# A change to a kernel

A Trainium2 kernel in raw Bass. Each change is traced through the code before it is run; then its result is given, and at the end why.

## The inputs

From the reference program:

~~~python
kernel_name = 'mk_hybrid_d1_jaxref_r8_6378d1'
~~~

The reference program's inputs, by name, type and shape:

~~~text
L0_attn_a_x: float32 [2, 1024, 512]
L0_attn_a_bv_q: float32 [4, 128]
L0_attn_a_bv_k: float32 [4, 128]
L0_attn_a_bv_v: float32 [4, 128]
L0_attn_b_Wqkv: float32 [512, 544]
L0_attn_b_Wo: float32 [512, 512]
L0_ffn_weight: float32 [512, 512]
L0_ffn_bias: float32 [512]
L0_ffn_gate_w: float32 [8, 512]
L0_ffn_in_channel_scale: float32 [8, 512]
L0_ffn_out_channel_scale: float32 [8, 512]
~~~

## The kernel

This version passes the check below. Parts that the changes do not touch are left out, as marked.

~~~python
from contextlib import ExitStack
import numpy as np
import concourse.bass as bass
import concourse.mybir as mybir
F32 = mybir.dt.float32
F32R = mybir.dt.float32r
BF16 = mybir.dt.bfloat16
ALU = mybir.AluOpType
ACT = mybir.ActivationFunctionType
AX = mybir.AxisListType
B, T, D = 2, 1024, 512
P = 128
NT = T // P
KT = D // P
CH = 512
NC = T // CH
TPC = CH // P
HA = 4
HB, DH = 32, 16
HP = P // 2
G = HB // 2
GQ = 4
QR = 32
E = 8
EPS = 1e-5
NEG = -1e30
R_SLOPE, R_OFF, R_MAX = 3 * DH, 3 * DH + 2, 3 * DH + 4
R_VALUE = R_SLOPE
NFIX = HP - R_SLOPE
NQS = 3
RS = 64
NPAIR = 3
NPB = 6
WORK = 2 * HA * T + 4 * TPC * CH + KT * CH
NKST = sum(2 * P * (a + 1) for a in range(NT // 2))
LEAD = 4
MAX_RATE = 3
THIRD_BEHIND = 1
MOVE_BEHIND = 4
TAIL_AT = 52
KEYS_AT = 3
GROUP_ORDER = ("exp", "max", "pv", "exp", "max")
LAG = 2
def plan():
    units, events, count = [], [], {"act": 0, "dve": 0}
    def unit(who, kind, *args):
        count[who] += 1
        units.append(dict(kind=kind, args=args, who=who, order=count[who], k=len(units), slot=len(units) % NPAIR))
        events.append(("unit", units[-1]))
    def step(kind, *args):
        events.append((kind,) + args)
    def norm(b, l, c, stats=TPC):
        for t in range(TPC * (c + 1) - stats, TPC * (c + 1)):
            step("stats", b, l, t)
        step("norm", b, l, c)
    def turn(b, l, c):
        for t in range(TPC * c, TPC * (c + 1), 2):
            unit("act", "turn", b, l, t)
    def outs(b, f, *tiles):
        for t in tiles:
            unit("dve", "out", b, f, t)
            if f == 1 and t % 2 == 1:
                step("store", b, t - 1)
    def head(b):
        norm(b, 0, 0)
        turn(b, 0, 0)
        step("qT", b, 0)
    def sigs(b, m):
        for i in range(0, TPC * (m // HA + 1), 2):
            unit("act", "sig", b, m, i)
    def attn_a(b, first, last, *between):
        between = list(between)
        for m in range(first, last):
            c = m // HA
            for i in range(0, TPC * (c + 1), 2):
                unit("act", "sig", b, m, i)
                if between:
                    between.pop(0)()
            if m >= 1:
                step("weigh", b, m - 1)
# ... lines 81 to 89 left out
    for b in range(B):
# ... lines 91 to 93 left out
        else:
            step("weigh", b, 2)
            norm(b, 0, 1)
            step("va", b, 1)
        turn(b, 0, 1)
        step("qT", b, 1)
        if b == 0:
            unit("dve", "wT", 0, 0)
            unit("dve", "wT", 0, 1)
            step("halves")
        attn_a(b, HA, HA + 1)
        norm(b, 1, 0)
        attn_a(b, HA + 1, HA + 2)
        turn(b, 1, 0)
        unit("dve", "logits", b, 0, 0)
        attn_a(b, HA + 2, HA + 3, lambda: step("soft", b, 0, 0), lambda: unit("act", "rT", b, 0, 0),
               lambda: unit("dve", "ins", b, 0, 0, 0), lambda: unit("dve", "ins", b, 0, 0, 1))
        attn_a(b, HA + 3, NC * HA, *[lambda t=t: outs(b, 0, t) for t in range(TPC)])
        norm(b, 2, 0)
# ... lines 113 to 132 left out
        def softmax(e):
            if e[0] == "unit":
                unit("act" if e[1] in ("exp", "tt") else "dve", e[1], b, *e[2:])
                if e[1] == "mt" and e[2] == THIRD_BEHIND:
                    step("stack", b, 2)
                if e[1] == "mt" and e[2] == MOVE_BEHIND:
                    step("stack", b, 3)
            else:
                step(e[0], b, *e[1:])
# ... lines 142 to 188 left out
    at, room_left = len(groups), 0
    first = []
    for qt in reversed(range(NT)):
# ... lines 192 to 203 left out
    for n, (qt, half, kt) in enumerate(groups):
# ... lines 205 to 221 left out
def after(qt, half, kt):
    if kt < qt:
        return []
    return [("late", 1, ("unit", "ot", qt, half))] + ([("late", 2, ("unit", "tt", qt)), ("late", 3, ("unit", "wo", qt))] if half == 1 else [])
# ... lines 226 to 238 left out
def build(nc, x_in, bv_q, bv_k, bv_v, wqkv_in, wo_in, w_in, bias_in, gate_in, ics_in, ocs_in, cq_in, ramp_in, out):
    units, events = plan()
    with ExitStack() as ctx:
        def sb(name, shape, dt=F32):
            return ctx.enter_context(nc.sbuf_tensor(name, shape, dt))
        def psum(name, shape, dt=F32):
            return ctx.enter_context(nc.psum_tensor(name, shape, dt))
        def sem(name):
            return ctx.enter_context(nc.semaphore(name))
# ... lines 248 to 251 left out
        with nc.sbuf_tensor("xn", [P, NT, D], F32) as xn:
            pass
        qT_hi = sb("qT_hi", [P, NC, KT, CH], F32R)
        with nc.sbuf_tensor("work", [P, WORK], F32) as work:
            pass
        with nc.sbuf_tensor("before_early", [P, WORK - KT * CH], F32):
            with nc.sbuf_tensor("q_early", [P, KT, CH], F32R) as q_early:
                pass
        qT_lo = [q_early, h_lo]
        qs = sb("qs", [P, NQS, G, 2 * P], F32R)
        pb = sb("pb", [P, NPB, 2, CH])
        with nc.sbuf_tensor("signs", [P, 2, KT, D], F32) as signs:
            pass
        kst_all = sb("kst_all", [P, 2, NKST], F32R)
        qs_words = qs[:, :, :, :].bitcast(F32)
        wqkv = sb("wqkv", [P, KT, HB * DH + 2 * DH])
        wk = sb("wk", [P, KT, 2, HP])
        wo = sb("wo", [P, KT, D])
        wT = sb("wT", [P, KT, D], F32R)
        narrow = sb("narrow", [P, T + 2 * D], F32R)
        rT = narrow[0:RS, 0:T]
        scales = narrow[0:RS, T:T + 2 * D].rearrange("r (a n) -> r a n", a=2)
        gateT = sb("gateT", [P, KT, E])
        bias_bc = sb("bias_bc", [P, D])
        vbc = sb("vbc", [P, D])
        wqk = sb("wqk", [P, HA])
        cq = narrow[P - 4 * NFIX:P, :].rearrange("r (g q) -> r g q", q=P)
        ramp = sb("ramp", [P, T])
        alpha = sb("alpha", [HA, 3])
        alpham = sb("alpham", [HA, 3])
        ones1 = sb("ones1", [1, P])
        ident = sb("ident", [P, P])
        identb = sb("identb", [P, P], BF16)
        negtri = sb("negtri", [P, P], BF16)
        negtriT = sb("negtriT", [P, P], BF16)
        neghalf = sb("neghalf", [P, NT])
        key_scale = sb("key_scale", [P, 2])
        st = sb("st", [P, NT, 6])
        mv = sb("mv", [P, NT, 2])
        ve = sb("ve", [P, NT])
        rstd = sb("rstd", [P, NT])
        lmax = sb("lmax", [P, NT])
        lsub = sb("lsub", [P, NT, E])
        lexp = sb("lexp", [P, NT, E])
        lsum = sb("lsum", [P, NT])
# ... lines 297 to 306 left out
        NQS_WORDS = G * 2 * P
        assert NQS_WORDS == HA * T == 2 * TPC * CH
        def area(at, *shape):
            n = int(np.prod(shape))
            names = "abcd"[:len(shape)]
            v = work[:, at:at + n]
            if len(shape) > 1:
                v = v.rearrange(f"p ({' '.join(names)}) -> p {' '.join(names)}", **dict(zip(names[1:], shape[1:])))
            return v
# ... lines 316 to 323 left out
        at = 2 * NQS_WORDS
        bv, hard, bsg, bdf, bnd = (area(at + 3 * P * i, 3, P)[0:HA] for i in range(5))
        at += 15 * P
        qks = area(at, P)[0:HA]
        sel = area(at + P, HA, P)[0:HA]
        at = 2 * NQS_WORDS + 2 * TPC * CH - 2 * D
        gate = area(at, D)[0:E]
        bias1 = area(at + D, D)[0:1]
        scale_raw = area(TPC * CH, 2, D)[0:RS]
        scale_lo = area(TPC * CH + 2 * D, 2, D)[0:RS]
        cq_raw = area(WORK - G * P, G, P)[P - 4 * NFIX:P]
        kst = [kst_all[:, :, P * a * (a + 1):P * (a + 1) * (a + 2)] for a in range(NT // 2)]
        keys = pb[:, KEYS_AT, :, :].rearrange("p a b -> p (a b)")
        kv = pb[:, KEYS_AT - 1, 0, :]
        otS = xnT[:, 0:2, CH:T]
        attT = xnT[:, 2, CH:T]
        att = xnT[:, 3, CH:T]
        pair = [psum(f"pair{i}", [P, 2, CH]) for i in range(NPAIR)]
        aux = [psum(f"aux{i}", [P, CH]) for i in range(2)]
        w_in_sem = sem("w_in_sem")
        x_loaded = [sem(f"x_loaded{i}") for i in range(NT // 2)]
        bind_loaded = sem("bind_loaded")
        small_loaded = sem("small_loaded")
        big_loaded = sem("big_loaded")
        scales_loaded = sem("scales_loaded")
        cq_loaded = sem("cq_loaded")
        cq_ready = sem("cq_ready")
        scales_step = sem("scales_step")
        stored = [sem(f"stored{i}") for i in range(NT // 2)]
        const_ready = sem("const_ready")
        bind_step = sem("bind_step")
        setup_pe = sem("setup_pe")
        setup_out = sem("setup_out")
        bias_copied = sem("bias_copied")
        sign_ready = sem("sign_ready")
        pads_ready = sem("pads_ready")
        filled = sem("filled")
        act_took = sem("act_took")
        dve_took = sem("dve_took")
        took = {"act": act_took, "dve": dve_took}
# ... lines 364 to 370 left out
        aw_masked = sem("aw_masked")
# ... lines 372 to 376 left out
        exp_ready = sem("exp_ready")
        hi_ready = sem("hi_ready")
        lo_ready = sem("lo_ready")
        os_ready = sem("os_ready")
        xf_added = sem("xf_added")
        keys_step = sem("keys_step")
        key_scale_step = sem("key_scale_step")
        qT_split = sem("qT_split")
        kst_ready = sem("kst_ready")
        halves_zeroed = sem("halves_zeroed")
        stack_moved = [sem(f"stack_moved{i}") for i in range(NT // 2)]
        max_split = sem("max_split")
        max_ready = sem("max_ready")
        max_moved = [sem(f"max_moved{i}") for i in range(2)]
        pv_done = sem("pv_done")
        ot_ready = sem("ot_ready")
        rec_ready = sem("rec_ready")
        block = ctx.enter_context(nc.Block())
        def took_at(u):
            return took[u["who"]], u["order"]
        unit_of = {(u["kind"],) + u["args"]: u for u in units}
        def turned(b, l, t):
            return took_at(unit_of["turn", b, l, t - t % 2])
        def norm_T(l, c):
            return xnT_early if (l, c) == (1, 0) else xnT[:, :, c * CH:(c + 1) * CH]
        norm_order = {e[1:]: n for n, e in enumerate(e for e in events if e[0] == "norm")}
        stats_order = {e[1:]: n for n, e in enumerate(e for e in events if e[0] == "stats")}
        def normed(b, l, t):
            return norm_order[b, l, t // TPC] * TPC + t % TPC + 1
        def ffn_index(b, f, c):
            return (2 * b + f) * NC + c
        def tile_index(b, f, t):
            return (2 * b + f) * NT + t
        def last_max(b, qt):
            return unit_of["max", b, qt, qt // TPC, G - 1]
        def last_exp(b, qt):
            return unit_of["exp", b, qt, 1, qt, 1]
        exp_list = {b: [u for u in units if u["kind"] == "exp" and u["args"][0] == b] for b in range(B)}
        exp_index = {u["k"]: n for b in range(B) for n, u in enumerate(exp_list[b])}
        PV_PER = sum(2 * (q + 1) for q in range(NT))
        MASKS = TPC
        def pv_index(b, qt, half, kt):
            return b * PV_PER + qt * (qt + 1) + half * (qt + 1) + kt
        def diag_widths(c, i):
            return max(i * P - c * CH, 0)
        @block.sync
        def _(eng):
            xv = x_in.rearrange("b (t p) d -> b p t d", p=P)
            ov = out.rearrange("b (t p) d -> b p t d", p=P)
            def move_stack(b, a):
                if b == 0 and a == 0:
                    eng.wait_ge(cq_ready, 1)
                eng.wait_ge(*took_at(unit_of["q", b, a // 2, KT - 1]))
                if a >= NQS:
                    eng.wait_ge(filled, last_exp(b, 2 * (a - NQS) + 1)["k"] + 1)
# ... lines 432 to 447 left out
            for e in events:
# ... lines 449 to 457 left out
                elif e[0] == "unit" and e[1]["kind"] == "mt":
                    b, qt = e[1]["args"]
                    eng.wait_ge(*took_at(e[1]))
                    for j in range(2):
                        for n, m in enumerate((mT_hi, mT_lo)):
# ... lines 463 to 466 left out
                eng.wait_ge(done, 16 * B)
        @block.gpsimd
        def _(eng):
            eng.memset(ident[:, :], 0.0).then_inc(const_ready, 1)
            eng.memset(sel[:, :, :], 0.0).then_inc(const_ready, 1)
            eng.memset(negtri[:, :], 0.0).then_inc(const_ready, 1)
            eng.memset(negtriT[:, :], 0.0).then_inc(const_ready, 1)
            eng.memset(ones1[:, :], 1.0).then_inc(const_ready, 1)
            eng.memset(neghalf[:, :], -0.5).then_inc(const_ready, 1)
            eng.wait_ge(const_ready, 6)
            eng.affine_select(out=ident[:, :], in_=ident[:, :], compare_op=ALU.not_equal, fill=1.0,
                              base=0, pattern=[[-1, P]], channel_multiplier=1).then_inc(const_ready, 1)
            eng.affine_select(out=sel[:, :, :], in_=sel[:, :, :], compare_op=ALU.not_equal, fill=1.0,
                              base=0, pattern=[[-1, HA], [0, P]], channel_multiplier=1).then_inc(const_ready, 1)
            eng.affine_select(out=negtri[:, :], in_=negtri[:, :], compare_op=ALU.is_ge, fill=NEG,
                              base=0, pattern=[[-1, P]], channel_multiplier=1).then_inc(const_ready, 1)
            eng.affine_select(out=negtriT[:, :], in_=negtriT[:, :], compare_op=ALU.is_ge, fill=NEG,
                              base=0, pattern=[[1, P]], channel_multiplier=-1).then_inc(const_ready, 1)
            eng.wait_ge(const_ready, 10)
            eng.tensor_copy(identb[:, :], ident[:, :]).then_inc(const_ready, 1)
            eng.memset(rstk[:, :, :], 0.0).then_inc(pads_ready, 1)
            eng.memset(wk[:, :, :, :], 0.0).then_inc(pads_ready, 1)
            eng.memset(vb[:, :, :], 0.0).then_inc(pads_ready, 1)
            eng.wait_ge(pads_ready, 3)
            eng.memset(vb[:, :, DH:DH + 1], 1.0).then_inc(pads_ready, 1)
            eng.memset(scale_raw, 0.0).then_inc(pads_ready, 1)
            def pad_weights():
                eng.wait_ge(big_loaded, 16 * 11)
                for j in range(2):
                    for part in range(3):
                        eng.tensor_copy(wk[:, :, j, part * DH:(part + 1) * DH], wqkv[:, :, HB * DH:HB * DH + DH]
                                        ).then_inc(pads_ready, 1)
                eng.tensor_copy(wk[:, :, 0, R_VALUE:HP], wqkv[:, :, HB * DH + DH:]).then_inc(pads_ready, 1)
            def after_norm(b, l, c):
                n = norm_order[b, l, c]
                mine = slice(TPC * c, TPC * (c + 1))
                eng.wait_ge(ln_var, n + 1)
                eng.tensor_tensor(rstd[:, mine], ve[:, mine], neghalf[:, mine], ALU.pow).then_inc(ln_rstd, 1)
                for t in range(TPC):
                    tile = TPC * c + t
                    if l in (1, 3):
                        eng.wait_ge(bias_copied, 1)
                        eng.wait_ge(xn_ready, normed(b, l, tile))
                        eng.tensor_tensor(x[:, tile, :], x[:, tile, :], bias_bc[:, :], ALU.add).then_inc(biased, 1)
            def stage_a_values(b, c):
                eng.wait_ge(setup_out, 2)
                if b > 0 and c == 0:
                    eng.wait_ge(pv_done, b * PV_PER)
                for t in range(TPC * c, TPC * (c + 1)):
                    eng.wait_ge(xn_ready, normed(b, 0, t))
                    eng.tensor_tensor(va[:, t, :], xn[:, t, :], vbc[:, :], ALU.mult).then_inc(va_ready, 1)
            def mask(u):
                b, m, i0 = u["args"]
                c = m // HA
                for i in (i0, i0 + 1):
                    if i >= TPC * c:
                        w = diag_widths(c, i)
                        blk = aw[m % 2][:, i, w:w + P]
                        eng.wait_ge(*took_at(u))
                        eng.affine_select(out=blk, in_=blk, compare_op=ALU.is_ge, fill=0.0, base=0,
                                          pattern=[[1, P]], channel_multiplier=-1).then_inc(aw_masked, 1)
            def stack_keys(b, c):
                eng.wait_ge(keys_step, 5 * (b * NC + c + 1))
                eng.wait_ge(biased, NT * (2 * b + 1))
                for a in (2 * c, 2 * c + 1):
                    n_k = 2 * P * (a + 1)
                    for j in range(2):
                        r = j * HP
                        eng.tensor_tensor(kst[a][r:r + HP, j, :], keys[r:r + HP, 0:n_k], ramp[r:r + HP, T - n_k:T],
                                          ALU.add).then_inc(kst_ready, 1)
                eng.wait_ge(kst_ready, b * NT + (c + 1) * NT // 2)
            for e in events:
                if e[0] == "norm":
                    after_norm(*e[1:])
                elif e[0] == "va":
                    stage_a_values(*e[1:])
                    if e[1:] == (0, 1):
                        pad_weights()
                elif e[0] == "halves":
                    eng.wait_ge(*took_at(unit_of["wT", 0, 1]))
                    eng.wait_ge(aw_masked, MASKS * HA)
                    eng.memset(kst_all[HP:P, 0, :].bitcast(F32), 0.0).then_inc(halves_zeroed, 1)
                    eng.wait_ge(halves_zeroed, 1)
                    eng.memset(kst_all[0:HP, 1, :].bitcast(F32), 0.0).then_inc(halves_zeroed, 1)
                    eng.wait_ge(halves_zeroed, 2)
                elif e[0] == "unit" and e[1]["kind"] == "sig":
                    mask(e[1])
                elif e[0] == "unit" and e[1]["kind"] == "k":
                    stack_keys(*e[1]["args"])
        @block.scalar
        def _(eng):
            eng.dma_start(bv[:, 0, :], bv_q).then_inc(bind_loaded, 16)
            eng.dma_start(bv[:, 1, :], bv_k).then_inc(bind_loaded, 16)
            eng.dma_start(bv[:, 2, :], bv_v).then_inc(bind_loaded, 16)
# ... lines 561 to 576 left out
            eng.dma_start(wo[:, :, :], wo_in.rearrange("(k p) n -> p k n", p=P)).then_inc(big_loaded, 16)
            eng.dma_start(ramp[:, :], ramp_in).then_inc(big_loaded, 16)
            for e in events:
                if e[0] == "sign":
                    eng.wait_ge(w_in_sem, 16)
                    eng.activation(wsg, wraw, ACT.Sign).then_inc(sign_ready, 1)
                if e[0] == "soft":
                    _, b, f, c = e
                    mine = slice(TPC * c, TPC * (c + 1))
                    eng.wait_ge(*took_at(unit_of["logits", b, f, c]))
                    eng.activation(lexp[:, mine, :], lsub[:, mine, :], ACT.Exp).then_inc(exp_ready, 1)
                if e[0] == "pv":
                    _, b, qt, half, kt = e
                    if kt == qt:
                        eng.wait_ge(pv_done, pv_index(b, qt, half, kt) + 1)
                        if qt > 0:
                            eng.wait_ge(filled, unit_of["ot", b, qt - 1, half]["k"] + 1)
                        eng.activation(otS[:, half, :], aux[half][:, :], ACT.Copy).then_inc(ot_ready, 1)
                if e[0] != "unit":
# ... lines 596 to 605 left out
                elif kind == "sig":
                    b, m, i = args
                    c = m // HA
                    if m >= 2 and i == 0:
                        eng.wait_ge(av_done, b * HA * NC + m - 1)
                    if i + 1 < TPC * c:
                        eng.activation(aw[m % 2][:, i:i + 2, :], bank[:, :, :], ACT.Sigmoid).then_inc(act_took, 1)
# ... lines 613 to 619 left out
                elif kind == "ins":
                    b, f, c, kp = args
                    eng.wait_ge(*took_at(u))
                    if c >= 1 and kp == 0:
                        eng.wait_ge(filled, unit_of["out", b, f, TPC * c - 1]["k"] + 1)
                    eng.activation(h_hi[:, 2 * kp:2 * kp + 2, :], hf[c][:, kp, :, :], ACT.Copy).then_inc(hi_ready, 1)
                elif kind == "out":
# ... lines 627 to 633 left out
                elif kind == "k":
                    b, c = args
                    if c > 0:
                        eng.wait_ge(filled, unit_of["v", b, c - 1]["k"] + 1)
                        eng.wait_ge(keys_step, 5 * (b * NC + c - 1) + 1)
                    eng.activation(kv, bank[:, 0, :], ACT.Copy).then_inc(act_took, 1)
                elif kind == "v":
# ... lines 641 to 643 left out
                                   ACT.Copy).then_inc(act_took, 1)
                elif kind == "tt":
                    b, qt = args
                    if qt > 0:
                        eng.wait_ge(filled, unit_of["wo", b, qt - 1]["k"] + 1)
                    eng.activation(attT, bank[:, 0, :], ACT.Copy).then_inc(act_took, 1)
                elif kind == "exp":
                    b, n = args[0], exp_index[u["k"]]
                    if n == KEYS_AT:
                        eng.wait_ge(kst_ready, (b + 1) * NT)
                    if n in (NPB - 2, NPB - 1):
                        eng.wait_ge(stack_moved[0], 16 * 28 * (b + 1))
                        eng.wait_ge(stack_moved[1], 16 * 28 * (b + 1))
                    if n >= NPB:
                        _, qt, half, kt, _ = exp_list[b][n - NPB]["args"]
                        eng.wait_ge(pv_done, pv_index(b, qt, half, kt) + 1)
                    eng.activation(pb[:, n % NPB, :, :], bank[:, :, :], ACT.Exp).then_inc(act_took, 1)
        @block.tensor
        def _(eng):
            def room(u):
                if u["k"] >= NPAIR:
                    eng.wait_ge(*took_at(units[u["k"] - NPAIR]))
            eng.wait_ge(const_ready, 11)
            eng.wait_ge(bind_step, 7)
            eng.transpose(aux[0][:, 0:HA], qks[:, :], ident[0:HA, 0:HA]).then_inc(setup_pe, 1)
            for h in range(HA):
                mm = eng.matmul(aux[1][:, h * P:(h + 1) * P], sel[:, h, :], bnd[:, 2, :], start=True, stop=True)
            mm.then_inc(setup_pe, 1)
            def weigh(b, m):
                c, h = divmod(m, HA)
                n = b * HA * NC + m
                eng.wait_ge(*took_at(unit_of["sig", b, m, TPC * (c + 1) - 2]))
                eng.wait_ge(aw_masked, MASKS * (n + 1))
                eng.wait_ge(va_ready, NT * b + TPC * (c + 1))
                if m >= 2:
# ... lines 679 to 681 left out
                for t in range(TPC * c, TPC * c + TPC):
                    lo = (t - TPC * c) * P
                    for i in range(t + 1):
                        mm = eng.matmul(aux[n % 2][:, lo:lo + P], aw[m % 2][:, i, lo:lo + P],
                                        va[:, i, h * P:(h + 1) * P], start=(i == 0), stop=(i == t))
                mm.then_inc(av_done, 1)
            def pv(b, qt, half, kt):
                if kt == 0 and qt * 2 + half >= 2:
                    eng.wait_ge(ot_ready, (b * NT + qt) * 2 + half - 1)
                for gp in range(2):
                    u = unit_of["exp", b, qt, half, kt, gp]
                    eng.wait_ge(*took_at(u))
                    for i in range(2):
                        j = 2 * gp + i
                        mm = eng.matmul(aux[half][j * QR:(j + 1) * QR, :], vb[:, kt, :],
                                        pb[:, exp_index[u["k"]] % NPB, i, :], start=(kt == 0), stop=(kt == qt),
                                        tile_position=(0, j * QR))
                mm.then_inc(pv_done, 1)
            for e in events:
                if e[0] == "weigh":
# ... lines 702 to 751 left out
                elif kind == "ins":
                    _, f, c, kp = args
                    eng.wait_ge(*took_at(unit_of["rT", b, f, c]))
                    for i in range(2):
                        k = 2 * kp + i
# ... lines 757 to 778 left out
                elif kind == "v":
                    _, c = args
                    eng.wait_ge(*took_at(unit_of["k", b, c]))
                    for t in range(TPC):
                        mm = eng.transpose(bank[:, 0, t * P:(t + 1) * P], kv[:, t * P:(t + 1) * P], ident[:, :])
                elif kind == "max":
                    _, qt, c, g = args
                    w = min(CH, (qt + 1) * P - c * CH)
                    diag = c == qt // TPC
                    eng.wait_ge(halves_zeroed, 2)
                    eng.wait_ge(kst_ready, b * NT + 2 * (qt // 2) + 2)
                    eng.wait_ge(stack_moved[qt // 2], 16 * 28 * (b + 1))
                    for i in range(2):
                        mm = eng.matmul(bank[:, i, 0:w], qs[:, qt // 2 % NQS, g, qt % 2 * P:(qt % 2 + 1) * P],
                                        kst[qt // 2][:, i, c * CH:c * CH + w], start=True, stop=not diag)
                    if diag:
                        for i in range(2):
                            mm = eng.matmul(bank[:, i, w - P:w], identb[:, :], negtri[:, :], start=False, stop=True)
                elif kind == "mt":
                    _, qt = args
                    if qt < TPC:
                        eng.wait_ge(*took_at(last_max(b, qt)))
                    else:
                        eng.wait_ge(max_ready, b * (NT - TPC) + qt - TPC + 1)
                    mm = eng.transpose(bank[0:HB, 0, 0:P], nmx[:, qt % 2, :], ident[:, :])
                elif kind == "exp":
                    _, qt, half, kt, gp = args
                    g = (2 * half + gp) * GQ
                    eng.wait_ge(max_moved[qt % 2], 16 * 4 * ((b * NT + qt) // 2 + 1))
                    eng.wait_ge(*took_at(unit_of["v", b, NC - 1]))
                    for i in range(2):
                        mm = eng.matmul(bank[:, i, :], kst[qt // 2][:, i, kt * P:(kt + 1) * P],
                                        qs[:, qt // 2 % NQS, g:g + GQ, qt % 2 * P:(qt % 2 + 1) * P],
                                        start=True, stop=kt < qt)
                    if kt == qt:
                        for i in range(2):
                            mm = eng.matmul(bank[:, i, :], identb[:, :],
                                            negtriT[:, :].unsqueeze(1).to_broadcast([P, GQ, P]),
                                            start=False, stop=True)
                elif kind == "ot":
                    _, qt, half = args
                    eng.wait_ge(ot_ready, (b * NT + qt) * 2 + half + 1)
                    for g in range(GQ):
                        mm = eng.transpose(bank[:, 0, g * P:(g + 1) * P], otS[:, half, g * P:(g + 1) * P], ident[:, :])
                elif kind == "tt":
                    _, qt = args
                    eng.wait_ge(*took_at(unit_of["ot", b, qt, 1]))
                    for kt in range(KT):
                        mm = eng.transpose(bank[:, 0, kt * P:(kt + 1) * P], att[:, kt * P:(kt + 1) * P], ident[:, :])
                elif kind == "wo":
                    _, qt = args
                    eng.wait_ge(*took_at(unit_of["tt", b, qt]))
                    for kt in range(KT):
                        mm = eng.matmul(bank[:, 0, :], attT[:, kt * P:(kt + 1) * P], wo[:, kt, :],
                                        start=(kt == 0), stop=(kt == KT - 1))
                mm.then_inc(filled, 1)
        @block.vector
        def _(eng):
            eng.wait_ge(bind_loaded, 48)
            eng.tensor_reduce(alpha[:, :], bv[:, :, :], AX.X, ALU.add, apply_absolute_value=True).then_inc(bind_step, 1)
            eng.tensor_scalar(bsg[:, :, :], bv[:, :, :], 0.0, 2.0, ALU.is_ge, ALU.mult).then_inc(bind_step, 1)
            eng.wait_ge(bind_step, 2)
            eng.tensor_scalar(alpham[:, :], alpha[:, :], 1.0 / P, None, ALU.mult).then_inc(bind_step, 1)
            eng.wait_ge(bind_step, 3)
            eng.scalar_tensor_tensor(out=hard[:, :, :], in0=bsg[:, :, :], scalar=-1.0,
                                     in1=alpham[:, :].unsqueeze(2).to_broadcast([HA, 3, P]),
                                     op0=ALU.add, op1=ALU.mult).then_inc(bind_step, 1)
            eng.wait_ge(bind_step, 4)
            eng.tensor_tensor(bdf[:, :, :], hard[:, :, :], bv[:, :, :], ALU.subtract).then_inc(bind_step, 1)
            eng.wait_ge(bind_step, 5)
            eng.tensor_tensor(bnd[:, :, :], bdf[:, :, :], bv[:, :, :], ALU.add).then_inc(bind_step, 1)
            eng.wait_ge(bind_step, 6)
            eng.scalar_tensor_tensor(out=qks[:, :], in0=bnd[:, 0, :], scalar=4.0 * float(P) ** -0.5,
                                     in1=bnd[:, 1, :], op0=ALU.mult, op1=ALU.mult).then_inc(bind_step, 1)
            eng.wait_ge(setup_pe, 1)
            eng.tensor_copy(wqk[:, :], aux[0][:, 0:HA]).then_inc(setup_out, 1)
            eng.wait_ge(setup_pe, 2)
            eng.tensor_copy(vbc[:, :], aux[1][:, :]).then_inc(setup_out, 1)
            eng.wait_ge(const_ready, 11)
            eng.tensor_reduce(key_scale[:, 1:2], ident[:, R_VALUE:HP], AX.X, ALU.add).then_inc(key_scale_step, 1)
            eng.wait_ge(key_scale_step, 1)
            eng.tensor_scalar(key_scale[:, 0:1], key_scale[:, 1:2], -float(DH) ** -0.5, float(DH) ** -0.5,
                              ALU.mult, ALU.add).then_inc(key_scale_step, 1)
            def channel_scales():
                eng.wait_ge(scales_loaded, 128)
                eng.tensor_copy(scales[:, :, :], scale_raw).then_inc(scales_step, 1)
                eng.wait_ge(cq_loaded, 16)
                eng.tensor_copy(cq[:, :, :], cq_raw).then_inc(cq_ready, 1)
                eng.wait_ge(scales_step, 1)
                eng.tensor_tensor(scale_lo[QR:RS], scale_raw[QR:RS], scales[QR:RS, :, :].bitcast(F32), ALU.subtract
                                  ).then_inc(scales_step, 1)
                eng.wait_ge(scales_step, 2)
                eng.tensor_copy(scales[QR:RS, :, :], scale_lo[QR:RS]).then_inc(scales_step, 1)
            def tile_ready(b, l, t):
                if l == 0:
                    eng.wait_ge(x_loaded[t // 2], 16 * (b + 1))
                elif l == 1:
                    eng.wait_ge(xa_added, b * HA * NC + HA * (t // TPC + 1))
                elif l == 2:
                    eng.wait_ge(xf_added, tile_index(b, 0, t) + 1)
                else:
                    eng.wait_ge(*took_at(unit_of["wo", b, t]))
            def norm(b, l, c):
                n = norm_order[b, l, c]
                tiles = range(TPC * c, TPC * (c + 1))
                mine = slice(TPC * c, TPC * (c + 1))
                for t in tiles:
                    eng.wait_ge(ln_stats, stats_order[b, l, t] + 1)
                    eng.bn_aggr(mv[:, t, :], st[:, t, :]).then_inc(ln_aggr, 1)
                eng.wait_ge(ln_aggr, (n + 1) * TPC)
                eng.tensor_scalar(ve[:, mine], mv[:, mine, 1], EPS, None, ALU.add).then_inc(ln_var, 1)
                if l == 3:
                    for a in (2 * c, 2 * c + 1):
                        eng.wait_ge(stack_moved[a], 16 * 28 * (b + 1))
                eng.wait_ge(ln_rstd, n + 1)
                for t in tiles:
                    eng.tensor_scalar(xn[:, t, :], x[:, t, :], mv[:, t, 0:1], rstd[:, t:t + 1],
                                      ALU.subtract, ALU.mult).then_inc(xn_ready, 1)
            def route(b, f, c):
                n = ffn_index(b, f, c)
# ... lines 899 to 915 left out
            for e in events:
# ... lines 917 to 951 left out
                elif kind == "wT":
                    _, kp = args
                    eng.tensor_copy(wT[:, 2 * kp:2 * kp + 2, :], bank[:, :, :]).then_inc(dve_took, 1)
                elif kind == "logits":
                    _, f, c = args
                    mine = slice(TPC * c, TPC * (c + 1))
                    lg = bank[:, 0, 0:TPC * E].rearrange("p (t e) -> p t e", e=E)
                    eng.tensor_reduce(lmax[:, mine], lg, AX.X, ALU.max).then_inc(soft_step, 1)
                    eng.wait_ge(soft_step, 6 * ffn_index(b, f, c) + 1)
                    eng.tensor_tensor(lsub[:, mine, :], lg, lmax[:, mine].unsqueeze(2).to_broadcast([P, TPC, E]),
                                      ALU.subtract).then_inc(dve_took, 1)
                elif kind == "ins":
                    _, f, c, kp = args
# ... lines 965 to 970 left out
                    eng.tensor_tensor(h_lo[:, 2 * kp:2 * kp + 2, :], hf[c][:, kp, :, :],
                                      h_hi[:, 2 * kp:2 * kp + 2, :].bitcast(F32), ALU.subtract).then_inc(lo_ready, 1)
                elif kind == "out":
                    _, f, t = args
# ... lines 975 to 977 left out
                    eng.tensor_tensor(o, bank[:, 0, :], o, ALU.mult).then_inc(dve_took, 1)
                    eng.wait_ge(*took_at(u))
                    eng.wait_ge(biased, n + 1)
                    eng.tensor_tensor(x[:, t, :], o, x[:, t, :], ALU.add).then_inc(xf_added, 1)
                elif kind == "q":
                    _, c, k = args
                    eng.wait_ge(qT_split, (b * NC + c) * KT + k + 1)
                    eng.tensor_tensor(qT_lo[c][:, k, :], bank[:, 0, :], qT_hi[:, c, k, :].bitcast(F32), ALU.subtract
                                      ).then_inc(dve_took, 1)
                elif kind == "k":
                    _, c = args
                    eng.wait_ge(key_scale_step, 2)
                    cols = slice(c * CH, (c + 1) * CH)
                    eng.wait_ge(*took_at(u))
                    eng.tensor_scalar(keys[:, cols], kv, key_scale[:, 0:1], None, ALU.mult).then_inc(keys_step, 1)
                    eng.wait_ge(keys_step, 5 * (b * NC + c) + 1)
                    for n, r in enumerate((QR, HP + QR)):
                        eng.tensor_copy(kst[-1][r:r + DH, n, cols], keys[r:r + DH, cols]).then_inc(keys_step, 1)
                        eng.wait_ge(keys_step, 5 * (b * NC + c) + 2 * n + 2)
                        eng.tensor_tensor(keys[r:r + DH, cols], keys[r:r + DH, cols],
                                          kst[-1][r:r + DH, n, cols].bitcast(F32), ALU.subtract).then_inc(keys_step, 1)
                elif kind == "max":
                    _, qt, c, g = args
                    w = min(CH, (qt + 1) * P - c * CH)
                    o = mx[:, qt % 2, c, :] if qt >= TPC else nmx[:, qt % 2, :]
                    if 2 <= qt < TPC and g == 0:
                        eng.wait_ge(filled, unit_of["mt", b, qt - 2]["k"] + 1)
                    o = o.rearrange("p (j g) -> p j g", j=2)[:, :, g]
                    eng.tensor_reduce(o, bank[:, :, 0:w], AX.X, ALU.max, negate=True).then_inc(dve_took, 1)
                    if c == qt // TPC and g == G - 1 and qt >= TPC:
                        eng.wait_ge(*took_at(u))
                        eng.wait_ge(filled, unit_of["mt", b, qt - 2]["k"] + 1)
                        eng.tensor_tensor(nmx[:, qt % 2, :], mx[:, qt % 2, 0, :], mx[:, qt % 2, 1, :], ALU.min
                                          ).then_inc(max_ready, 1)
                elif kind == "mt":
# ... lines 1013 to 1017 left out
                    eng.tensor_tensor(mT_lo[:, qt % 2, :], bank[0:HB, 0, 0:P], mT_hi[:, qt % 2, :].bitcast(F32),
                                      ALU.subtract).then_inc(dve_took, 1)
                elif kind == "ot":
                    _, qt, half = args
                    o = bank[:, 0, :].rearrange("p (h d) -> p h d", d=QR)
                    eng.reciprocal(rec[:, half, :].unsqueeze(2), o[:, :, DH:DH + 1]).then_inc(rec_ready, 1)
                    eng.wait_ge(rec_ready, (b * NT + qt) * 2 + half + 1)
                    if qt > 0 and half == 0:
                        eng.wait_ge(filled, unit_of["tt", b, qt - 1]["k"] + 1)
                    eng.tensor_tensor(att[:, half * D // 2:(half + 1) * D // 2].rearrange("p (h d) -> p h d", d=DH),
                                      o[:, :, 0:DH], rec[:, half, :].unsqueeze(2).to_broadcast([P, HB // 2, DH]),
                                      ALU.mult).then_inc(dve_took, 1)
                elif kind == "wo":
                    _, qt = args
                    eng.tensor_tensor(x[:, qt, :], bank[:, 0, :], x[:, qt, :], ALU.add).then_inc(dve_took, 1)
def split12(v):
    hi = (((v.view(np.uint32) + np.uint32(0x800)) >> np.uint32(12)) << np.uint32(12)).view(np.float32)
    return hi, v - hi
# ... lines 1036 to 1039 left out
    ramp = np.zeros((P, T), np.float32)
# ... lines 1041 to 1052 left out
_INS = ["L0_attn_a_x", "L0_attn_a_bv_q", "L0_attn_a_bv_k", "L0_attn_a_bv_v", "L0_attn_b_Wqkv", "L0_attn_b_Wo",
        "L0_ffn_weight", "L0_ffn_bias", "L0_ffn_gate_w", "L0_ffn_in_channel_scale", "L0_ffn_out_channel_scale"]
def kernel(**inputs):
    import concourse.bacc as _bacc
    from concourse.bass_utils import run_bass_kernel_spmd as _run
    nc = _bacc.Bacc("TRN2", target_bir_lowering=False, num_devices=1)
    arrays = {f"in_{n}_dram": np.ascontiguousarray(inputs[n]) for n in _INS}
    cq, ramp = constants()
    arrays["slope_rows_dram"], arrays["position_rows_dram"] = cq, ramp
    args = [nc.dram_tensor(n, a.shape, mybir.dt.from_np(a.dtype), kind="ExternalInput").ap() for n, a in arrays.items()]
    out = nc.dram_tensor("out_0_dram", (B, T, D), F32, kind="ExternalOutput").ap()
    build(nc, *args, out)
    r = _run(nc, [arrays], core_ids=[0])
    return r.results[0]["out_0_dram"]
~~~

## The check

Each version is built for the chip and then run in the instruction-level simulator with its race detector on. The run must end, and the outputs must be finite and agree with the reference within bounds. A version can fail by a data race, a semaphore race, a deadlock, NaN or inf, wrong values, a read of memory that it has not written, or a refusal by the build. The simulator fills memory that was never written with NaN and refuses most reads of bytes that still belong to an earlier tile. The race detector takes semaphore waits and drains, with what follows from them, as order. Queue order serves between TensorE's matmuls and transposes, except in the row-tile case below; on another engine it does not order a compute instruction's write after an earlier compute instruction's read, whatever the distance. It also counts as data races, when nothing orders them, two engines on one PSUM bank and 32-partition quadrant, reads included; two matmuls from different row tiles of one tiling mode into one bank and quadrant; and two Pool instructions in which different Q7 cores both read or both write the same 16 partitions, the cores being counted from each operand's start partition. A wait on an engine's compute instruction covers its earlier compute instructions. Most reads of SBUF or PSUM bytes last written under another tensor's name are refused, padding included.

## Change 1, to the kernel above

~~~diff
--- before.py
+++ after.py
@@ -18,6 +18,7 @@
 HA = 4
 HB, DH = 32, 16
 HP = P // 2
+HEADS = (slice(0, HP), slice(HP, P))
 G = HB // 2
 GQ = 4
 QR = 32
@@ -27,6 +28,7 @@
 R_SLOPE, R_OFF, R_MAX = 3 * DH, 3 * DH + 2, 3 * DH + 4
 R_VALUE = R_SLOPE
 NFIX = HP - R_SLOPE
+CONSTS = 13
 NQS = 3
 RS = 64
 NPAIR = 3
@@ -100,7 +102,6 @@
         if b == 0:
             unit("dve", "wT", 0, 0)
             unit("dve", "wT", 0, 1)
-            step("halves")
         attn_a(b, HA, HA + 1)
         norm(b, 1, 0)
         attn_a(b, HA + 1, HA + 2)
@@ -262,7 +263,9 @@
         pb = sb("pb", [P, NPB, 2, CH])
         with nc.sbuf_tensor("signs", [P, 2, KT, D], F32) as signs:
             pass
-        kst_all = sb("kst_all", [P, 2, NKST], F32R)
+        kst_all = sb("kst_all", [P, NKST], F32R)
+        assert NKST <= 2 * KT * D
+        sb("signs_rest", [P, 2 * KT * D - NKST])
         qs_words = qs[:, :, :, :].bitcast(F32)
         wqkv = sb("wqkv", [P, KT, HB * DH + 2 * DH])
         wk = sb("wk", [P, KT, 2, HP])
@@ -281,9 +284,11 @@
         alpham = sb("alpham", [HA, 3])
         ones1 = sb("ones1", [1, P])
         ident = sb("ident", [P, P])
-        identb = sb("identb", [P, P], BF16)
         negtri = sb("negtri", [P, P], BF16)
         negtriT = sb("negtriT", [P, P], BF16)
+        place = sb("place", [P, HP + P], BF16)
+        after_q = sb("after_q", [P, P], BF16)
+        before_k = sb("before_k", [P, P], BF16)
         neghalf = sb("neghalf", [P, NT])
         key_scale = sb("key_scale", [P, 2])
         st = sb("st", [P, NT, 6])
@@ -332,7 +337,8 @@
         scale_raw = area(TPC * CH, 2, D)[0:RS]
         scale_lo = area(TPC * CH + 2 * D, 2, D)[0:RS]
         cq_raw = area(WORK - G * P, G, P)[P - 4 * NFIX:P]
-        kst = [kst_all[:, :, P * a * (a + 1):P * (a + 1) * (a + 2)] for a in range(NT // 2)]
+        kst = [kst_all[:, P * a * (a + 1):P * (a + 1) * (a + 2)] for a in range(NT // 2)]
+        lower, upper = place[:, HP:HP + P], place[:, 0:P]
         keys = pb[:, KEYS_AT, :, :].rearrange("p a b -> p (a b)")
         kv = pb[:, KEYS_AT - 1, 0, :]
         otS = xnT[:, 0:2, CH:T]
@@ -351,6 +357,7 @@
         scales_step = sem("scales_step")
         stored = [sem(f"stored{i}") for i in range(NT // 2)]
         const_ready = sem("const_ready")
+        mask_ready = sem("mask_ready")
         bind_step = sem("bind_step")
         setup_pe = sem("setup_pe")
         setup_out = sem("setup_out")
@@ -383,7 +390,6 @@
         key_scale_step = sem("key_scale_step")
         qT_split = sem("qT_split")
         kst_ready = sem("kst_ready")
-        halves_zeroed = sem("halves_zeroed")
         stack_moved = [sem(f"stack_moved{i}") for i in range(NT // 2)]
         max_split = sem("max_split")
         max_ready = sem("max_ready")
@@ -473,7 +479,10 @@
             eng.memset(negtriT[:, :], 0.0).then_inc(const_ready, 1)
             eng.memset(ones1[:, :], 1.0).then_inc(const_ready, 1)
             eng.memset(neghalf[:, :], -0.5).then_inc(const_ready, 1)
-            eng.wait_ge(const_ready, 6)
+            eng.memset(place[:, :], 0.0).then_inc(const_ready, 1)
+            eng.memset(after_q[:, HP:P], NEG).then_inc(const_ready, 1)
+            eng.memset(before_k[:, 0:HP], NEG).then_inc(const_ready, 1)
+            eng.wait_ge(const_ready, 9)
             eng.affine_select(out=ident[:, :], in_=ident[:, :], compare_op=ALU.not_equal, fill=1.0,
                               base=0, pattern=[[-1, P]], channel_multiplier=1).then_inc(const_ready, 1)
             eng.affine_select(out=sel[:, :, :], in_=sel[:, :, :], compare_op=ALU.not_equal, fill=1.0,
@@ -482,8 +491,6 @@
                               base=0, pattern=[[-1, P]], channel_multiplier=1).then_inc(const_ready, 1)
             eng.affine_select(out=negtriT[:, :], in_=negtriT[:, :], compare_op=ALU.is_ge, fill=NEG,
                               base=0, pattern=[[1, P]], channel_multiplier=-1).then_inc(const_ready, 1)
-            eng.wait_ge(const_ready, 10)
-            eng.tensor_copy(identb[:, :], ident[:, :]).then_inc(const_ready, 1)
             eng.memset(rstk[:, :, :], 0.0).then_inc(pads_ready, 1)
             eng.memset(wk[:, :, :, :], 0.0).then_inc(pads_ready, 1)
             eng.memset(vb[:, :, :], 0.0).then_inc(pads_ready, 1)
@@ -530,11 +537,8 @@
                 eng.wait_ge(biased, NT * (2 * b + 1))
                 for a in (2 * c, 2 * c + 1):
                     n_k = 2 * P * (a + 1)
-                    for j in range(2):
-                        r = j * HP
-                        eng.tensor_tensor(kst[a][r:r + HP, j, :], keys[r:r + HP, 0:n_k], ramp[r:r + HP, T - n_k:T],
-                                          ALU.add).then_inc(kst_ready, 1)
-                eng.wait_ge(kst_ready, b * NT + (c + 1) * NT // 2)
+                    eng.tensor_tensor(kst[a], keys[:, 0:n_k], ramp[:, T - n_k:T], ALU.add).then_inc(kst_ready, 1)
+                eng.wait_ge(kst_ready, (b * NC + c + 1) * 2)
             for e in events:
                 if e[0] == "norm":
                     after_norm(*e[1:])
@@ -542,13 +546,6 @@
                     stage_a_values(*e[1:])
                     if e[1:] == (0, 1):
                         pad_weights()
-                elif e[0] == "halves":
-                    eng.wait_ge(*took_at(unit_of["wT", 0, 1]))
-                    eng.wait_ge(aw_masked, MASKS * HA)
-                    eng.memset(kst_all[HP:P, 0, :].bitcast(F32), 0.0).then_inc(halves_zeroed, 1)
-                    eng.wait_ge(halves_zeroed, 1)
-                    eng.memset(kst_all[0:HP, 1, :].bitcast(F32), 0.0).then_inc(halves_zeroed, 1)
-                    eng.wait_ge(halves_zeroed, 2)
                 elif e[0] == "unit" and e[1]["kind"] == "sig":
                     mask(e[1])
                 elif e[0] == "unit" and e[1]["kind"] == "k":
@@ -650,7 +647,7 @@
                 elif kind == "exp":
                     b, n = args[0], exp_index[u["k"]]
                     if n == KEYS_AT:
-                        eng.wait_ge(kst_ready, (b + 1) * NT)
+                        eng.wait_ge(kst_ready, (b + 1) * NT // 2)
                     if n in (NPB - 2, NPB - 1):
                         eng.wait_ge(stack_moved[0], 16 * 28 * (b + 1))
                         eng.wait_ge(stack_moved[1], 16 * 28 * (b + 1))
@@ -663,7 +660,7 @@
             def room(u):
                 if u["k"] >= NPAIR:
                     eng.wait_ge(*took_at(units[u["k"] - NPAIR]))
-            eng.wait_ge(const_ready, 11)
+            eng.wait_ge(const_ready, CONSTS)
             eng.wait_ge(bind_step, 7)
             eng.transpose(aux[0][:, 0:HA], qks[:, :], ident[0:HA, 0:HA]).then_inc(setup_pe, 1)
             for h in range(HA):
@@ -785,15 +782,18 @@
                     _, qt, c, g = args
                     w = min(CH, (qt + 1) * P - c * CH)
                     diag = c == qt // TPC
-                    eng.wait_ge(halves_zeroed, 2)
-                    eng.wait_ge(kst_ready, b * NT + 2 * (qt // 2) + 2)
+                    eng.wait_ge(mask_ready, 6)
+                    eng.wait_ge(kst_ready, b * NT // 2 + qt // 2 + 1)
                     eng.wait_ge(stack_moved[qt // 2], 16 * 28 * (b + 1))
-                    for i in range(2):
-                        mm = eng.matmul(bank[:, i, 0:w], qs[:, qt // 2 % NQS, g, qt % 2 * P:(qt % 2 + 1) * P],
-                                        kst[qt // 2][:, i, c * CH:c * CH + w], start=True, stop=not diag)
+                    for i, mine in enumerate(HEADS):
+                        mm = eng.matmul(bank[:, i, 0:w], qs[mine, qt // 2 % NQS, g, qt % 2 * P:(qt % 2 + 1) * P],
+                                        kst[qt // 2][mine, c * CH:c * CH + w], start=True, stop=not diag)
                     if diag:
-                        for i in range(2):
-                            mm = eng.matmul(bank[:, i, w - P:w], identb[:, :], negtri[:, :], start=False, stop=True)
+                        for i, mine in enumerate(HEADS):
+                            eng.matmul(bank[:, i, w - P:w], lower[mine, :], after_q[mine, :], start=False, stop=False)
+                        for i, mine in enumerate(HEADS):
+                            mm = eng.matmul(bank[:, i, w - HP:w], upper[mine, :], after_q[mine, 0:HP],
+                                            start=False, stop=True)
                 elif kind == "mt":
                     _, qt = args
                     if qt < TPC:
@@ -806,14 +806,18 @@
                     g = (2 * half + gp) * GQ
                     eng.wait_ge(max_moved[qt % 2], 16 * 4 * ((b * NT + qt) // 2 + 1))
                     eng.wait_ge(*took_at(unit_of["v", b, NC - 1]))
-                    for i in range(2):
-                        mm = eng.matmul(bank[:, i, :], kst[qt // 2][:, i, kt * P:(kt + 1) * P],
-                                        qs[:, qt // 2 % NQS, g:g + GQ, qt % 2 * P:(qt % 2 + 1) * P],
+                    for i, mine in enumerate(HEADS):
+                        mm = eng.matmul(bank[:, i, :], kst[qt // 2][mine, kt * P:(kt + 1) * P],
+                                        qs[mine, qt // 2 % NQS, g:g + GQ, qt % 2 * P:(qt % 2 + 1) * P],
                                         start=True, stop=kt < qt)
                     if kt == qt:
-                        for i in range(2):
-                            mm = eng.matmul(bank[:, i, :], identb[:, :],
-                                            negtriT[:, :].unsqueeze(1).to_broadcast([P, GQ, P]),
+                        for i, mine in enumerate(HEADS):
+                            eng.matmul(bank[:, i, :].rearrange("p (g q) -> p g q", q=P)[:, :, 0:HP], lower[mine, :],
+                                       before_k[mine, HP:P].unsqueeze(1).to_broadcast([HP, GQ, HP]),
+                                       start=False, stop=False)
+                        for i, mine in enumerate(HEADS):
+                            mm = eng.matmul(bank[:, i, :], upper[mine, :],
+                                            before_k[mine, :].unsqueeze(1).to_broadcast([HP, GQ, P]),
                                             start=False, stop=True)
                 elif kind == "ot":
                     _, qt, half = args
@@ -854,7 +858,12 @@
             eng.tensor_copy(wqk[:, :], aux[0][:, 0:HA]).then_inc(setup_out, 1)
             eng.wait_ge(setup_pe, 2)
             eng.tensor_copy(vbc[:, :], aux[1][:, :]).then_inc(setup_out, 1)
-            eng.wait_ge(const_ready, 11)
+            eng.wait_ge(const_ready, CONSTS)
+            for j in range(2):
+                mine = HEADS[j]
+                eng.tensor_copy(place[mine, HP:P], ident[mine, mine]).then_inc(mask_ready, 1)
+                eng.tensor_copy(after_q[mine, 0:HP], negtri[mine, mine]).then_inc(mask_ready, 1)
+                eng.tensor_copy(before_k[mine, HP:P], negtriT[mine, mine]).then_inc(mask_ready, 1)
             eng.tensor_reduce(key_scale[:, 1:2], ident[:, R_VALUE:HP], AX.X, ALU.add).then_inc(key_scale_step, 1)
             eng.wait_ge(key_scale_step, 1)
             eng.tensor_scalar(key_scale[:, 0:1], key_scale[:, 1:2], -float(DH) ** -0.5, float(DH) ** -0.5,
@@ -992,10 +1001,10 @@
                     eng.tensor_scalar(keys[:, cols], kv, key_scale[:, 0:1], None, ALU.mult).then_inc(keys_step, 1)
                     eng.wait_ge(keys_step, 5 * (b * NC + c) + 1)
                     for n, r in enumerate((QR, HP + QR)):
-                        eng.tensor_copy(kst[-1][r:r + DH, n, cols], keys[r:r + DH, cols]).then_inc(keys_step, 1)
+                        eng.tensor_copy(kst[-1][r:r + DH, cols], keys[r:r + DH, cols]).then_inc(keys_step, 1)
                         eng.wait_ge(keys_step, 5 * (b * NC + c) + 2 * n + 2)
                         eng.tensor_tensor(keys[r:r + DH, cols], keys[r:r + DH, cols],
-                                          kst[-1][r:r + DH, n, cols].bitcast(F32), ALU.subtract).then_inc(keys_step, 1)
+                                          kst[-1][r:r + DH, cols].bitcast(F32), ALU.subtract).then_inc(keys_step, 1)
                 elif kind == "max":
                     _, qt, c, g = args
                     w = min(CH, (qt + 1) * P - c * CH)
~~~

### Trace

**Step 1. Hunks.**
- Names `HEADS` (0:64, 64:128) and `CONSTS = 13`. `step("halves")` leaves the plan.
- `kst_all` goes from [P,2,NKST] to [P,NKST]; filler `signs_rest` follows.
- `identb` goes. `place` [P,192], `after_q` and `before_k` [P,128] arrive in BF16, with views `lower` and `upper`.
- Semaphore `mask_ready` is added, `halves_zeroed` removed.
- Pool setup: three more memsets, gate 6→9, the gate at 10 and the `identb` copy removed. `stack_keys` does one add per `a`; the zeroing branch is removed.
- ACT `exp` gate on `kst_ready`; PE gate 11→13.
- PE `max` and `exp` contract over 64 rows per head, with two masking matmuls per head.
- DVE: six copies into the mask tensors; the key split drops an index of `kst[-1]`.

**Step 2. Layout.** NKST = 256·(1+2+3+4) = 2560 words. `signs` holds 2·4·512 = 4096 words, so `signs_rest` is 1536 words. Together they are 16384 bytes, exactly the span of `signs`, so `wqkv` starts clear of it. The old `kst_all` took 20480 bytes. The new BF16 tensors add 384+256+256 bytes and drop 256, so total space shrinks.

**Step 3. Constant counts.** Pool memsets `ident, sel, negtri, negtriT, ones1, neghalf, place, after_q, before_k` give 9, and `wait_ge(const_ready, 9)` precedes the four in-place selects, giving 13. PE and DVE wait for 13. Did the removed wait at 10 guard anything else? It ordered the `ident` select before the `identb` copy. The following memsets touch `rstk`, `wk`, `vb` and `scale_raw`. `scale_raw` is work words 2048..3071, while `sel` starts at 8192+1920+128 = 10240. No printed overlap exists.

**Step 4. Mask tensors.** The `place` memset covers columns 0..191. DVE then writes `place[mine, HP:P]` from `ident[mine, mine]`, a 64×64 identity in both halves. `after_q` gets columns 64..127 by memset and 0..63 by DVE; `before_k` the other way round. Every byte is written under its own name. Each DVE copy has a single input starting at the same partition as its output. The six increments all come from DVE, and PE waits for 6, the final value. `exp` lacks that wait, but the first exp needs maxima moved after `mt`, which follows `max` on PE, so the wait has already passed.

**Step 5. Mask for `max`.** `negtri[q,k]` is NEG for k>q. `lower[r,q]` is 1 for q=r<64, zero for q≥64. Its product gives row q<64 the values `after_q[q,k]`: NEG for q<k<64 and for all k≥64. `upper[r,q]` is 1 for q=64+r. Its output is `w-HP:w`, and `after_q[r,0:64]` gives NEG for k'>r. Row 0 has k=1..127 masked, row 64 has k=65..127, row 127 none. Head 1 uses rows 64..127 holding the same triangle. This equals the old mask.

**Step 6. Mask for `exp`.** Rows are k, columns (g,q), and `negtriT` is NEG for q<k. `lower` with `before_k[mine, HP:P]` covers k<64, q<64. `upper` with `before_k[mine,:]` gives k=64+r: NEG for q<64 and for q'<r. Output [128,4,64] matches the operand [64,4,64]; the second is 512 columns on both sides. The pair k<64, q≥64 needs no mask. Values agree.

**Step 7. PSUM banks and row tiles.** Could heads from row tiles 0 and 64 meet in one bank? `pair` is [P,2,512] F32, 2 KiB per index i, and every new matmul pairs `bank[:, i, ...]` with `HEADS[i]`. Tile 0 writes only bank 0 and tile 64 only bank 1, masks included. Slot reuse by a unit of another shape goes through `room(u)`, which waits for the evacuation of unit k-3. `start=True` covers w or 512 columns before the masks accumulate on them; each bank has one open group.

**Step 8. Completion.** `filled` is raised by the final matmul alone, in tile 64. Does this cover tile 0? The Trainium skill's TensorE page says matmuls complete in program order even when packed in tiles, and that one increment on the last is sound. Closed.

**Step 9. Operand legality.** `kst` and `qs` are both F32R and `place` and masks both BF16, so types agree. Starts 0 and 64 match legal row tiles, and the output starts at partition 0. No explicit `tile_position` is given. Nothing printed shows the builder refusing inference at start 64. This stays a small residual risk.

**Step 10. Lost zeros.** The zero halves cancelled the other head's rows. Contraction now takes 64 rows only, so those rows never enter. Pool writes all 128 rows of `kst[a]`. For `a=1` n_k is 512, for `a=3` 1024; the largest read ends at (qt+1)·128 ≤ n_k. No unwritten or `signs` byte is read.

**Step 11. Waits lost with `halves`.** These were took of `wT` 1 and `aw_masked` 16. Who now orders `kst` writes after `signs` reads? The first writer is DVE in unit k, after its `wT` copy. That copy takes a filled bank; the common DVE wait is left out, but the evacuation itself depends on it. Pool writes after `keys_step` 5, a DVE increment later still. Masks on Pool wait for their own `took_at(u)`, and `rstd` writes wait `ln_var`, behind the earlier DVE reads. The old start-64 Pool operands, where core numbering shifted, are gone; the new adds start at 0.

**Step 12. `kst_ready`.** There are two increments per chunk, four per batch. `stack_keys` waits 2, 4, 6, 8. `max` waits 4b+qt//2+1: 1 for qt=0, 4 for qt=7, 8 at the end. `exp` on ACT waits 4 then 8. Pool alone increments. No target exceeds supply.

**Step 13. Key split.** Rows 32..47 and 96..111 of `kst[-1]` serve as scratch, disjoint from each other. `keys_step` waits 5n+1, +2, +4 are unchanged. The Pool add for c=0 writes only `kst[0]` and `kst[1]`. In batch 1 the scratch write follows the DVE evacuations of batch 0, which depend on its exp matmuls.

**Step 14. Weighing.** Masks, counts, aliasing and banks all close. The riskiest new access is head 1's accumulation from row tile 64 beside head 0's; the pairing of `bank[:, i, ...]` with `HEADS[i]` closes it. The forecast is a pass, with residual doubt over builder handling of the tile at 64.

Verdict before the run: it passes the check (chance of passing: 84 in 100).

### Result

The version passed the check. It also gave the right result on a Trainium2 chip.

## Why change 1 passed

A near version failed with a data race:

~~~text
RaceCondition: Serialization hazard (Pool instruction with Q7 core 0 writing SBUF partitions 64-79 then Pool instruction with Q7 core 4 writing SBUF partitions 64-79): the earlier instruction is Pool instruction #24 and engine Pool is only synchronized with Pool instructions through #18 when the current instruction issues; two Q7 cores both reading, or both writing, the same 16 SBUF partitions at the same time can corrupt data and hang the Pool engine (seen on trn2 hardware). Make the Pool engine wait for the earlier instruction's completion before it issues the current one.
Earlier instruction:
[cut]
~~~

From that version to this one:

~~~diff
--- before.py
+++ after.py
@@ -492,10 +492,4 @@
             eng.affine_select(out=negtriT[:, :], in_=negtriT[:, :], compare_op=ALU.is_ge, fill=NEG,
                               base=0, pattern=[[1, P]], channel_multiplier=-1).then_inc(const_ready, 1)
-            eng.wait_ge(const_ready, CONSTS)
-            for j in range(2):
-                mine = slice(j * HP, (j + 1) * HP)
-                eng.tensor_copy(place[mine, HP:P], ident[mine, mine]).then_inc(mask_ready, 1)
-                eng.tensor_copy(after_q[mine, 0:HP], negtri[mine, mine]).then_inc(mask_ready, 1)
-                eng.tensor_copy(before_k[mine, HP:P], negtriT[mine, mine]).then_inc(mask_ready, 1)
             eng.memset(rstk[:, :, :], 0.0).then_inc(pads_ready, 1)
             eng.memset(wk[:, :, :, :], 0.0).then_inc(pads_ready, 1)
@@ -668,5 +662,4 @@
                     eng.wait_ge(*took_at(units[u["k"] - NPAIR]))
             eng.wait_ge(const_ready, CONSTS)
-            eng.wait_ge(mask_ready, 6)
             eng.wait_ge(bind_step, 7)
             eng.transpose(aux[0][:, 0:HA], qks[:, :], ident[0:HA, 0:HA]).then_inc(setup_pe, 1)
@@ -790,4 +783,5 @@
                     w = min(CH, (qt + 1) * P - c * CH)
                     diag = c == qt // TPC
+                    eng.wait_ge(mask_ready, 6)
                     eng.wait_ge(kst_ready, b * NT // 2 + qt // 2 + 1)
                     eng.wait_ge(stack_moved[qt // 2], 16 * 28 * (b + 1))
@@ -866,4 +860,9 @@
             eng.tensor_copy(vbc[:, :], aux[1][:, :]).then_inc(setup_out, 1)
             eng.wait_ge(const_ready, CONSTS)
+            for j in range(2):
+                mine = HEADS[j]
+                eng.tensor_copy(place[mine, HP:P], ident[mine, mine]).then_inc(mask_ready, 1)
+                eng.tensor_copy(after_q[mine, 0:HP], negtri[mine, mine]).then_inc(mask_ready, 1)
+                eng.tensor_copy(before_k[mine, HP:P], negtriT[mine, mine]).then_inc(mask_ready, 1)
             eng.tensor_reduce(key_scale[:, 1:2], ident[:, R_VALUE:HP], AX.X, ALU.add).then_inc(key_scale_step, 1)
             eng.wait_ge(key_scale_step, 1)
~~~

The place most easily broken is the setup of `place`, `after_q` and `before_k`. In partitions 64-127, 64 columns of each come from copies with `mine = HEADS[1]`, starting at partition 64; the other columns come from Pool's memsets. In this version those copies run in the vector block, after `eng.wait_ge(const_ready, CONSTS)`, and each increments `mask_ready`. No Pool core takes part, and the wait orders them after Pool's memsets and selects.

The near version had the same six copies on Pool, directly before `eng.memset(rstk[:, :, :], 0.0)` and `eng.memset(wk[:, :, :, :], 0.0)`, with no wait between. In a Pool instruction the cores are counted from the operand's start partition. A copy starting at 64 has core 0 writing 64-79; a memset starting at 0 over all partitions has core 4 writing them. The message reports that pair of cores, with Pool synchronized only through #18 while the earlier instruction is #24. The earlier one is likely one of the `j = 1` copies and the later one likely one of those memsets; the message is cut before naming them. The rule comes from the message and from the check's text.

The new `kst[a]` adds take `keys[:, 0:n_k]` and start at 0, so they keep one core map. The row-tile pairing of `bank[:, i, ...]` with `HEADS[i]` also holds.

The trace in hindsight. The forecast was right. Step 4 decided the mask set-up: the six increments "all come from DVE", after the wait for 13. Step 11 noticed that "old start-64 Pool operands, where core numbering shifted, are gone". Neither linked the two by asking what start-64 copies on Pool would do beside the start-0 memsets. Step 14 ranked the row tiles first; Step 7 closes those soundly. The pass settles Step 9's doubt that the builder accepts row tile 64 without `tile_position`. Step 11's order of `kst` writes after `signs` reads rested partly on left-out lines, as did Step 13's order between batches; the passing run reports no race there.

To carry over. When a change adds half-height operands starting at partition 64, check which engine runs them: on Pool, compare the cores counted from that start with those of neighbouring start-0 instructions, and look for a completion wait between them.
